# A change to a kernel

A Trainium2 kernel in raw Bass. Each change is traced through the code before it is run; then its result is given, and at the end why.

## The inputs

From the reference program:

~~~python
kernel_name = 'mk_xattn_ffn_d2_seqx_r4_6bf1f6'
~~~

The reference program's inputs, by name, type and shape:

~~~text
x: float32 [16, 128, 512]
ctx_2048: float32 [16, 128, 512]
L0_xattn_Wi: float32 [1536, 16]
L0_xattn_bi: float32 [16]
L0_xattn_Wf: float32 [1536, 16]
L0_xattn_bf: float32 [16]
L0_xattn_ln_scale: float32 [512]
L0_ffn_rms_weight: float32 [512]
L0_ffn_router_w: float32 [512, 8]
L0_ffn_w_gate: float32 [8, 512, 256]
L0_ffn_w_up: float32 [8, 512, 256]
L0_ffn_w_down: float32 [8, 256, 512]
L0_ffn_sw_gate: float32 [512, 256]
L0_ffn_sw_up: float32 [512, 256]
L0_ffn_sw_down: float32 [256, 512]
L1_xattn_q_w: float32 [512, 2048]
L1_xattn_q_b: float32 [2048]
L1_xattn_k_w: float32 [512, 2048]
L1_xattn_k_b: float32 [2048]
L1_xattn_v_w: float32 [512, 2048]
L1_xattn_v_b: float32 [2048]
L1_xattn_ki_w: float32 [512, 2048]
L1_xattn_ki_b: float32 [2048]
L1_xattn_vi_w: float32 [512, 2048]
L1_xattn_vi_b: float32 [2048]
L1_xattn_o_w: float32 [2048, 512]
L1_xattn_o_b: float32 [512]
L1_xattn_nq_s: float32 [2048]
L1_xattn_nkt_s: float32 [2048]
L1_xattn_nki_s: float32 [2048]
L1_ffn_weight: float32 [512, 512]
L1_ffn_bias: float32 [512]
~~~

## The kernel

This version passes the check below. Parts that the changes do not touch are left out, as marked.

~~~python
from contextlib import ExitStack
import numpy as np
import concourse.bass as bass
from concourse import mybir
F32 = mybir.dt.float32
F32R = mybir.dt.float32r
BF16 = mybir.dt.bfloat16
U32 = mybir.dt.uint32
ALU = mybir.AluOpType
ACT = mybir.ActivationFunctionType
AX = mybir.AxisListType.X
P = 128
B, S, D = 16, 128, 512
# ... lines 14 to 16 left out
G = B // GB
# ... lines 18 to 22 left out
H1, DH1 = 16, 128
INNER = H1 * DH1
# ... lines 25 to 38 left out
        self.eng, self.sem, self.base, self.done, self.i, self.per = eng, sem, 0, 0, 0, 0
# ... lines 40 to 48 left out
class Phase:
# ... lines 50 to 66 left out
    def sem(self, name):
        self.sems.append(self.nc.alloc_semaphore(name=f"{self.name}_{name}"))
        return self.sems[-1]
    def hold(self, eng, sem):
        eng.sem_inc(sem, 1)
# ... lines 72 to 79 left out
class RowStats:
# ... lines 81 to 96 left out
    def root(self, act):
        act.wait_ge(self.aggregated, 1)
        self.nc.scalar.activation(self.K.rstd[:], self.K.mv[:, :, 1], ACT.Sqrt, bias=self.K.eps5[:, 0:1]
# ... lines 100 to 118 left out
def values_and_gates(nc, K, M, A, E1, x_split, lead, trail, a, v_dram, tail_dram, split_dram, xn_dram, ct_dram, g_dram):
    with Phase(nc, "values") as ph:
        sb, sem = ph.sb, ph.sem
        QUADS = H1 // 4
        FOURS = [(q, g) for q in range(QUADS) for g in range(G) if (q, g) not in DEFERRED + [TAIL] + LAST_LATE]
        OF = [(q, g * GB + b) for q, g in FOURS for b in range(GB)]
        UNITS = len(OF)
        OPENS = [OF.index((q, 0)) for q in range(QUADS)] + [UNITS]
# ... lines 127 to 129 left out
        GATES = [18 + (UNITS - 13 - 18) // 3 * g for g in range(G)]
# ... lines 131 to 133 left out
        raw = A.gmax[:, 2:4, :].rearrange("p k n -> p (k n)").rearrange("p (c n) -> p c n", c=C)
# ... lines 135 to 137 left out
        out = [sb("out", [P, 4, GB, DH1]), A.out]
# ... lines 139 to 143 left out
        bias = sb("bias", [64, 1])
# ... lines 145 to 158 left out
        turned, lead_done, trail_done, plain_done = sem("turned"), sem("lead_done"), sem("trail_done"), sem("plain_done")
        wl_done, wt_done = sem("wl_done"), sem("wt_done")
        product, even_done, odd_done = sem("product"), sem("even_done"), sem("odd_done")
# ... lines 162 to 172 left out
        ps = K.ps
# ... lines 174 to 176 left out
        def _(sp):
# ... lines 178 to 201 left out
            sp.dma_start(bias[0:H0, :], a["L0_xattn_bi"].rearrange("(h a) -> h a", a=1)).then_inc(gates_loaded, 16)
            sp.dma_start(bias[32:32 + H0, :], a["L0_xattn_bf"].rearrange("(h a) -> h a", a=1)).then_inc(gates_loaded, 16)
# ... lines 204 to 212 left out
            for u in range(UNITS):
# ... lines 214 to 220 left out
                if u % 4 == 2 and u >= 6 and u < 6 + 4 * G:
                    g = (u - 6) // 4
                    sp.wait_ge(trail_done, (g + 1) * C)
# ... lines 224 to 267 left out
        def _(pool):
            own = Own(pool, own_pool)
            nc.gpsimd.memset(w_gate[:], 0.0)
            nc.gpsimd.memset(bias[:], 0.0).then_inc(cleared, 1)
# ... lines 272 to 275 left out
            for q in range(1, QUADS):
                pool.wait_ge(raw_loaded, 16 * q)
                if q > 1:
                    pool.wait_ge(product, OPENS[q - 1])
# ... lines 280 to 291 left out
        def _(act):
# ... lines 293 to 296 left out
            def turn_plain(t):
# ... lines 298 to 300 left out
                act.wait_ge(trail_done, t + 1)
# ... lines 302 to 311 left out
            for u in range(UNITS):
                if u + C < G * C:
                    turn_lead(u + C)
                if u % 2 == 0:
                    room(act, u)
                    act.wait_ge(product, u + 1)
# ... lines 318 to 327 left out
                for g in range(G):
# ... lines 329 to 340 left out
                    if at == 5:
# ... lines 342 to 355 left out
                        nc.scalar.activation(fa, fa, ACT.Ln, bias=1.0).then_inc(sp_done, 1)
# ... lines 357 to 367 left out
        def _(dve):
            own = Own(dve, own_dve)
            def turn_trail(t):
                g, c = divmod(t, C)
                dve.wait_ge(lead_done, t + 1)
                nc.vector.tensor_tensor(trail[:, c, g * N:(g + 1) * N], ps[:, bank(t), :],
                                        lead[:, c, g * N:(g + 1) * N].bitcast(F32), ALU.subtract).then_inc(trail_done, 1)
# ... lines 375 to 392 left out
            def open_gates(g):
# ... lines 394 to 396 left out
                nc.vector.scalar_tensor_tensor(irow[:], ps[0:32, 6, :], bias[0:32, :], part[0:32, :], ALU.add, ALU.add)
                nc.vector.scalar_tensor_tensor(part[32:64, :], ps[32:64, 6, :], bias[32:64, :], part[32:64, :], ALU.add,
# ... lines 399 to 420 left out
            for u in range(UNITS):
                if u + C < G * C:
                    turn_trail(u + C)
                if u % 2 == 1:
                    room(dve, u)
                    dve.wait_ge(product, u + 1)
# ... lines 427 to 460 left out
        def _(pe):
            def turn(t):
# ... lines 463 to 465 left out
                if t >= C:
                    last = t - C if t < C + 2 else t - 2
                    pe.wait_ge(trail_done, last + 1)
# ... lines 469 to 473 left out
            def unit(u):
# ... lines 475 to 477 left out
                if q == 0 and b % GB == 0:
                    pe.wait_ge(trail_done, (b // GB + 1) * C)
# ... lines 480 to 485 left out
                ins.then_inc(product, 1)
            def turn_x(g, c):
# ... lines 488 to 493 left out
                else:
                    pe.wait_ge(trail_done, G * C)
# ... lines 496 to 530 left out
            for u in range(UNITS):
# ... lines 532 to 547 left out
        ins = three_passes(nc, ps[:, TAIL_BANKS[b], :], split[:, 1, 0, c, rows], split[:, 1, 1, c, rows], tail_w[:, 0, c],
                           tail_w[:, 1, c], c == 0, c == C - 1)
    return ins
def heads_and_keys(nc, K, M, A, E1, tail_dram, tail_w, tail_v, ctx_dram, ln_scale, xn_dram, ct_dram, g_dram, split_dram, w_dram, b_dram, k_dram, rk):
    PER = H0
# ... lines 553 to 557 left out
    UNITS = PER * G
    with Phase(nc, "heads") as ph:
        sb, sem = ph.sb, ph.sem
# ... lines 561 to 570 left out
        raw = sb("raw", [P, 2, C, 2 * P])
# ... lines 572 to 589 left out
        product, key_done, ksq_done, total_blank, total_done = (
            sem("product"), sem("key_done"), sem("ksq_done"), sem("total_blank"), sem("total_done"))
# ... lines 592 to 594 left out
        def after(g, n):
            if n < PER:
                return g, n
            return ((g + 1) % G if isinstance(g, int) else within(nc, (g + 1) & (G - 1), G - 1)), n - PER
        def half(g):
            return g % 2 if isinstance(g, int) else within(nc, g & 1, 1)
        def raw_heads(g):
            return hraw[:, bass.ds(half(g), 1)].rearrange("p a b h e -> p (a b h) e")
        def lagging(g, n, step):
            q, m = divmod(n, PER)
            if not isinstance(g, int) or 0 <= (g + q) * PER + m < UNITS:
# ... lines 606 to 614 left out
        def from_unit(g, m, least):
            return not isinstance(g, int) or unit_number(g, m) >= least
# ... lines 617 to 620 left out
        EARLY = (G - 1) * GB
        block = ph.block()
        ps = K.ps
        @block.sync
        def _(sp):
# ... lines 626 to 654 left out
            def body(g, first, last=False):
                for n in range(PER):
# ... lines 657 to 677 left out
                    if n == LAG:
                        if not first:
                            sp.wait_ge(product, g * PER)
# ... lines 681 to 685 left out
                    if n == LAG and last:
# ... lines 687 to 691 left out
                        sp.dma_start(E1.wcol[:], E1.rms.rearrange("(c p) -> p c", p=P), allow_slow_non_contiguous=True
                                     ).then_inc(E1.small_loaded, 16)
                        sp.dma_start(E1.rw[:], E1.router.rearrange("(c p) e -> p c e", p=P)).then_inc(E1.small_loaded, 16)
# ... lines 695 to 701 left out
            for m in range(PER - LAG + 1, PER):
                if unit_number(G - 1, m) + 3 < UNITS:
# ... lines 704 to 706 left out
            sp.wait_ge(masked, UNITS + AHEAD)
            sp.wait_ge(dec_done, UNITS + 2)
# ... lines 709 to 717 left out
            sp.wait_ge(E1.small_loaded, 32)
            for k in range(2):
                sp.wait_ge(raw_loaded[k], 16 * (UNITS // 4))
# ... lines 721 to 726 left out
        def _(pool):
            pool.sem_inc(norm_done, FIRST)
            pool.sem_inc(res_done, FIRST)
# ... lines 730 to 738 left out
            def value(g, count, b):
                if b == 0:
                    pool.wait_ge(loaded_ctx, (count + 1) * GB * 16)
                    if not isinstance(g, int) or g > 1:
# ... lines 743 to 802 left out
            pool.wait_ge(product, (G - 1) * PER)
# ... lines 804 to 817 left out
        def _(act):
            nc.scalar.activation(K.scrap[:], K.ones[:, 0:1], ACT.Exp)
            def exp(g, n, first):
# ... lines 821 to 825 left out
                for b in range(GB):
                    ins = nc.scalar.activation(dec[:, n % 2, b], gmax[:, h // 2 % 4, h % 2 * N + b * S:h % 2 * N + (b + 1) * S],
                                               ACT.Exp, scale=-1.0,
                                               bias=M.nat[:, 0, bass.ds(g1, 1), b, h:h + 1].rearrange("p a h -> p (a h)"))
                ins.then_inc(dec_done, 1)
            def pair(g, k):
                act.wait_ge(pv, g * PER + 2 * k + 2)
                if k == 0 and not (isinstance(g, int) and g == 0):
# ... lines 834 to 849 left out
            def deviation(g):
                act.wait_ge(var_done, g + 1)
                nc.scalar.activation(small[:, 4], small[:, 3], ACT.Sqrt, bias=K.eps6[:, 0:1]).then_inc(std_done, 1)
            def weight_lead(g, m):
                act.wait_ge(raw_loaded[m // 2 % 2], (g * (PER // 4) + m // 4 + 1) * 16)
                if from_unit(g, m, 2):
                    act.wait_ge(product, unit_number(g, m) - 1)
# ... lines 857 to 859 left out
            def keep_key(g, m):
                u = unit_number(g, m)
                if isinstance(g, int) and u == 0:
                    act.wait_ge(kbias_loaded, 16)
                act.wait_ge(product, u + 1)
# ... lines 865 to 867 left out
                nc.scalar.activation(key[:, m % 2, :], ps[:, 6 + m % 2, :], ACT.Identity, bias=kbias[:, m:m + 1]
# ... lines 869 to 872 left out
                nc.scalar.activation(ksq[:, m % 2, :], ps[:, 6 + m % 2, :], ACT.Square, bias=kbias[:, m:m + 1]
# ... lines 874 to 902 left out
            for m in range(PER - LAG, PER + 1):
# ... lines 904 to 909 left out
                if m == PER - LAG + 6:
                    deviation(last)
                    act.wait_ge(early_agg, 1)
                    nc.scalar.activation(K.rstd[:, 0:EARLY], K.mv[:, 0:EARLY, 1], ACT.Sqrt, bias=K.eps5[:, 0:1]
                                         ).then_inc(early_root, 1)
                if m == PER:
                    act.wait_ge(early_ms, 1)
                    nc.scalar.activation(msq[:], msq[:], ACT.Sqrt, bias=K.eps6[:, 0:1]).then_inc(early_rms, 1)
            def keep_tail(b):
                act.wait_ge(tail_product, b + 1)
                if b == 0:
                    act.wait_ge(wt_done, UNITS)
# ... lines 922 to 925 left out
            nc.scalar.activation(rk[:], ps[:, 2, 0:B], ACT.Sqrt, scale=1.0 / INNER, bias=K.eps6[:, 0:1]).then_inc(rk_done, 1)
            keep_tail(1)
            act.wait_ge(late_agg, 1)
            nc.scalar.activation(K.rstd[:, EARLY:], K.mv[:, EARLY:, 1], ACT.Sqrt, bias=K.eps5[:, 0:1]).then_inc(late_root, 1)
# ... lines 930 to 933 left out
            for k in range(2):
                act.wait_ge(key_stored[k], 16 * (UNITS // 2))
# ... lines 936 to 1061 left out
        def _(pe):
# ... lines 1063 to 1086 left out
            def keys(g, m):
                u = unit_number(g, m)
                if m == 0:
                    pe.wait_ge(split_loaded, (g + 1) * 2 * C * 16)
                pe.wait_ge(wt_done, u + 1)
                if from_unit(g, m, 2):
                    pe.wait_ge(ksq_done, u - 1)
                part = lambda k, c: split[:, bass.ds(half(g), 1), k, c, :].rearrange("p a n -> p (a n)")
                for c in range(C):
                    ins = three_passes(nc, ps[:, 6 + m % 2, :], wl[:, m % 2, c, :], wt[:, m % 2, c, :], part(0, c),
                                       part(1, c), c == 0, c == C - 1)
                ins.then_inc(product, 1)
            def body(g, first):
                for n in range(PER):
                    keys_at(g, n, 0, keys, first)
# ... lines 1102 to 1108 left out
            for m in range(PER - LAG, PER):
                keys(G - 1, m)
# ... lines 1111 to 1113 left out
            pe.wait_ge(total_done, UNITS)
# ... lines 1115 to 1120 left out
def mlstm(nc, K, E1, x_split, a, tail_dram, tail_w, tail_v, v_dram, split_dram, ct_dram, k_dram, rk):
    xn_dram = nc.dram_tensor("xn_turned", [C, P, T], F32).ap()
    g_dram = nc.dram_tensor("running_max", [H0 * T], F32).ap()
    with Phase(nc, "mlstm") as ph:
        M, A = Gates(), Ahead()
        M.nat = ph.sb("nat", [P, 2, G, GB, H0])
        A.ctx, A.kT = ph.sb("ctx", [P, GB, D]), ph.sb("kT", [P, C, N])
        A.q, A.gmax = ph.sb("q", [P, 2, N]), ph.sb("gmax", [P, 4, 2 * N])
        A.out = E1.raw[:, 0:4 * GB * DH1].rearrange("p (k b d) -> p k b d", k=4, b=GB)
        A.v_stored = ph.sem("v_stored")
        A.loaded_ctx = ph.sem("loaded_ctx")
        A.g_ring = [ph.sem(f"g_ring{k}") for k in range(4)]
        A.q_ring = [ph.sem(f"q_ring{k}") for k in range(2)]
        A.kT_ring = [ph.sem(f"kT_ring{c}") for c in range(C)]
# ... lines 1135 to 1140 left out
    sb, sem = ph.sb, ph.sem
# ... lines 1142 to 1146 left out
    both = sb("both", [P, B, E])
# ... lines 1148 to 1150 left out
    before = sb("before", [P, P])
# ... lines 1152 to 1185 left out
        own = Own(dve, own_dve)
# ... lines 1187 to 1246 left out
def first_ffn_operands(outer, inner, a):
    E1 = FirstFfn()
    E1.raw, E1.raw_loaded = outer.sb("raw", [P, SHARED]), outer.sem("raw_loaded")
# ... lines 1250 to 1254 left out
    E1.loaded, E1.small_loaded = inner.sem("loaded"), inner.sem("small_loaded")
# ... lines 1256 to 1258 left out
def turned_and_shared(nc, K, R, E1, tail_w, tail_v, v_dram, lead, trail, normal, logits, rows_dram, gate_up_dram, rk, rk_dram):
    UP, DOWN = C * F, 2 * C * F
    GU = C * 2 * F
    EARLY = (G - 1) * GB
    with Phase(nc, "shared") as ph:
        sb, sem = ph.sb, ph.sem
# ... lines 1265 to 1279 left out
        staged, turned, lead_done, trail_done = sem("staged"), sem("turned"), sem("lead_done"), sem("trail_done")
# ... lines 1281 to 1285 left out
        ps = K.ps
# ... lines 1287 to 1320 left out
        def _(act):
            act.wait_ge(ms_done, 1)
            nc.scalar.activation(square[:], square[:], ACT.Sqrt, bias=K.eps6[:, 0:1]).then_inc(rms_done, 1)
            act.wait_ge(E1.small_loaded, 32)
            nc.scalar.activation(rw[:, :, 0, :], E1.rw[:], ACT.Copy).then_inc(rw_lead, 1)
            def turned_rows(g, at):
                for c in chunks(g)[at]:
                    bank = ps[:, 4 * (g % 2) + c, :]
                    act.wait_ge(turned, through(g, c))
                    nc.scalar.activation(lead[:, c, g * N:(g + 1) * N], bank, ACT.Identity, scale=E1.wcol[:, c:c + 1]
# ... lines 1331 to 1334 left out
            def keep_logits(g):
                act.wait_ge(tail_stored, 16)
                act.wait_ge(upright, g + 1)
                nc.scalar.activation(logits[:, g * GB:(g + 1) * GB, :],
                                     logit_bank(g)[:, 0:GB * E].rearrange("p (b e) -> p b e", b=GB),
                                     ACT.Identity).then_inc(logit_done, 1)
# ... lines 1341 to 1357 left out
        def _(dve):
            own = Own(dve, own_late)
            late = slice(EARLY, B)
            own(nc.vector.reciprocal(K.rstd[:, late], K.rstd[:, late]))
            own(nc.vector.tensor_tensor(square[:], K.mv[:, late, 1], K.rstd[:, late], ALU.mult))
            nc.vector.tensor_tensor(square[:], square[:], K.rstd[:, late], ALU.mult).then_inc(ms_done, 1)
# ... lines 1364 to 1373 left out
            own(nc.vector.tensor_tensor(E1.scale[:, late], K.rstd[:, late], square[:], ALU.mult))
            stage_rows(1)
            nc.vector.tensor_tensor(fold[:], K.ident[0:2 * E, 0:E], K.ident[0:2 * E, E:2 * E], ALU.add).then_inc(fold_done, 1)
            dve.wait_ge(E1.small_loaded, 32)
            dve.wait_ge(rw_lead, 1)
            nc.vector.tensor_tensor(rw[:, :, 1, :], E1.rw[:], rw[:, :, 0, :].bitcast(F32), ALU.subtract).then_inc(rw_trail, 1)
            for g in range(G):
                for c in chunks(g):
                    cols = slice(g * N, (g + 1) * N)
                    dve.wait_ge(lead_done, through(g, c))
                    nc.vector.scalar_tensor_tensor(trail[:, c, cols], ps[:, 4 * (g % 2) + c, :], E1.wcol[:, c:c + 1],
                                                   lead[:, c, cols].bitcast(F32), ALU.mult, ALU.subtract
                                                   ).then_inc(trail_done, 1)
# ... lines 1387 to 1408 left out
        def _(act):
            for k in range(2):
                cols = slice(k * D, (k + 1) * D)
                act.wait_ge(trail_done, G * C)
# ... lines 1413 to 1449 left out
        def _(pe):
            def turn_rows(g, at):
                pe.wait_ge(staged, g + 1)
                for c in chunks(g)[at]:
                    if g >= 2:
                        pe.wait_ge(trail_done, through(g - 2, c))
# ... lines 1456 to 1461 left out
            def route(g):
                if g == 0:
                    pe.wait_ge(rw_trail, 1)
                for k, c in enumerate(chunks(g)):
                    cols, w = slice(g * N, (g + 1) * N), rw[:, c].rearrange("p k e -> p (k e)")
                    pe.wait_ge(trail_done, through(g, c))
# ... lines 1468 to 1510 left out
            pe.wait_ge(E1.small_loaded, 32)
# ... lines 1512 to 1523 left out
            pe.wait_ge(trail_done, G * C)
# ... lines 1525 to 1529 left out
def routed_experts(nc, K, R, E1, rows_dram, hid_dram, y_dram, weights, parked, parked_raw, ct_dram, v_w):
# ... lines 1531 to 1536 left out
    with Phase(nc, "routed") as ph:
        sb, sem = ph.sb, ph.sem
# ... lines 1539 to 1544 left out
        raw = [E1.raw[:, 0:GU], sb("raw", [P, GU])[:]]
# ... lines 1546 to 1566 left out
        turned, lead_done, trail_done = sem("turned"), sem("lead_done"), sem("trail_done")
# ... lines 1568 to 1575 left out
        ps = K.ps
# ... lines 1577 to 1583 left out
        def counts(t, least):
            return not isinstance(t[0], int) or number(t) >= least
# ... lines 1586 to 1603 left out
        def from_tile(t, least):
            return not isinstance(t[0], int) or tile_of(t) >= least
# ... lines 1606 to 1696 left out
        def _(act):
# ... lines 1698 to 1773 left out
            def second_slot(t):
# ... lines 1775 to 1777 left out
                if isinstance(t[0], int) and t == (0, 5):
# ... lines 1779 to 1790 left out
        def _(dve):
# ... lines 1792 to 1803 left out
            def trail_of(t):
# ... lines 1805 to 1809 left out
                ins.then_inc(trail_done, 1)
# ... lines 1811 to 1832 left out
            dve.sem_inc(ready, FIRST)
# ... lines 1834 to 1865 left out
        def _(pe):
            def expert_of(t):
                return pe.value_load(R.expert[0:1, bass.ds(number(t), 1)], min_val=0, max_val=E - 1)
            def turn_rows(t):
                n, par = number(t), t[1] % 2
                pe.wait_ge(h_loaded[par], pair(t) * 16 + 16)
                if counts(t, 2):
                    pe.wait_ge(trail_done, n - 1)
# ... lines 1874 to 1876 left out
            def gate_up(t, e):
                n, par = number(t), t[1] % 2
                pe.wait_ge(ready, e + 1)
                pe.wait_ge(trail_done, n + 1)
# ... lines 1881 to 1942 left out
def queries(nc, K, R, A, L, parked, wo, q_ahead, y_dram, w_dram, b_dram, q_dram, v_dram, rstd, tern_w, tern_dram):
    W2 = 2 * P
    FIRST_HEADS = 8
    EARLY = FIRST_HEADS // 2
    HEADS_RING = 3
    RING = 4
    with Phase(nc, "queries") as ph:
        sb, sem = ph.sb, ph.sem
# ... lines 1951 to 1956 left out
        head = sb("head", [P, HEADS_RING, N])
# ... lines 1958 to 1961 left out
        raw = [sb("raw", [P, C, W2])[:], A.rkb[:].rearrange("p k n -> p (k n)").rearrange("p (c n) -> p c n", c=C)]
        wl = sb("wl", [P, EARLY, C, W2], F32R)
        bias = sb("bias", [P, H1])
# ... lines 1965 to 1967 left out
        raw_loaded, bias_loaded = [sem("raw_loaded0"), sem("raw_loaded1")], sem("bias_loaded")
# ... lines 1969 to 1972 left out
        turned, lead_done, trail_done = sem("turned"), sem("lead_done"), sem("trail_done")
        wl_done, wt_done, product, head_done, sq_done, total_done = (
            sem("wl_done"), sem("wt_done"), sem("product"), sem("head_done"), sem("sq_done"), sem("total_done"))
        q_stored = [sem(f"q_stored{k}") for k in range(HEADS_RING)]
        tern_loaded, abs_done, tern_sum, scaled, edged, low_done, tern_done, tern_turned, tern_copied, tern_stored = (
            sem("tern_loaded"), sem("abs_done"), sem("tern_sum"), sem("scaled"), sem("edged"), sem("low_done"),
# ... lines 1979 to 1991 stand in the diff
        def trail(g, c):
            return rows_split[:, g, 1, c, :]
        UNITS = [(h, g) for g in range(G) for h in range(FIRST_HEADS)]
        UNITS += [(h, g) for h in range(FIRST_HEADS, H1 - 4) for g in range(G)]
        UNITS += [(h, g) for g in range(G) for h in range(H1 - 4, H1)]
        SUMMED = {len(UNITS) - 4 * (G - 1 - g) + 2: g for g in range(G - 1)}
        PAIRS = H1 // 2
        CUTS = {}
        for g in range(G - 1):
            through = max(u for u, (h, of) in enumerate(UNITS) if of == g) + 1
            CUTS[through], CUTS[through + 1] = (4 * g, 4 * g + 1), (4 * g + 2, 4 * g + 3)
        LAST = [max(u for u, (h, g) in enumerate(UNITS) if h // 2 == p) for p in range(PAIRS)]
        TURNS = {FIRST_HEADS * g + at: [(g + 1) * C + c for c in cs] for g in range(G - 1) for at, cs in ((5, (0, 1)), (6, (2, 3)))}
# ... lines 2005 to 2007 left out
        def _(sp):
# ... lines 2009 to 2013 left out
            sp.dma_start(bias[:], b_dram.rearrange("(h p) -> p h", p=P), allow_slow_non_contiguous=True).then_inc(bias_loaded, 16)
            def load_ahead(kind):
                for tile, rows_in, by_element, late in A.loads:
                    if late == kind:
                        sp.dma_start(tile, rows_in, allow_slow_non_contiguous=by_element
                                     ).then_inc(ahead_loaded if kind else small_loaded, 16)
# ... lines 2020 to 2030 left out
            for u, (h, g) in enumerate(UNITS):
# ... lines 2032 to 2050 left out
                if u == 54:
                    sp.wait_ge(wt_done, 2 * PAIRS)
                    load_ahead(3)
                    sp.wait_ge(product, LAST[5] + 1)
                    for k in range(HEADS_RING):
                        sp.wait_ge(q_stored[k], 16 * len(range(k, 4, HEADS_RING)))
                    for j in range(4):
                        sp.dma_start(q_ahead[:, j, :], q_dram[j, :, 0:N]).then_inc(q_loaded, 16)
                sp.wait_ge(head_done, u + 1)
                sp.dma_start(q_dram[h, :, g * N:(g + 1) * N], head[:, u % HEADS_RING, :]).then_inc(q_stored[u % HEADS_RING], 16)
            sp.wait_ge(small_loaded, 16 * sum(late == 0 for *_, late in A.loads))
            sp.wait_ge(ahead_loaded, 16 * sum(late > 0 for *_, late in A.loads))
            sp.wait_ge(wo_loaded, 16 * len(A.pieces))
            sp.wait_ge(q_loaded, 16 * 4)
            for k in range(HEADS_RING):
                sp.wait_ge(q_stored[k], 16 * len(range(k, len(UNITS), HEADS_RING)))
        @block.gpsimd
        def _(pool):
            for b in range(B):
                if b >= RING:
                    pool.wait_ge(acc_done, b - RING + 1)
                for j in range(2):
                    nc.gpsimd.indirect_dma_start(
                        out=y[:, b % RING, j, :], out_offset=None, in_=y_dram,
                        in_offset=bass.IndirectOffsetOnAxis(ap=R.slot[:, j, b:b + 1], axis=0)
                    ).then_inc(fetched[b % RING], 16)
            for p in range(EARLY, PAIRS):
                pool.wait_ge(raw_loaded[p % 2], 16 * (p // 2 + 1))
                pool.wait_ge(product, LAST[p - EARLY] + 1)
# ... lines 2080 to 2083 left out
            pool.wait_ge(small_loaded, 16 * sum(late == 0 for *_, late in A.loads))
            for b in range(B):
                pool.wait_ge(product, BIASED + b)
# ... lines 2087 to 2090 left out
        def _(act):
# ... lines 2092 to 2097 left out
            def root(g):
                act.wait_ge(aggregated, g + 1)
                nc.scalar.activation(K.rstd[:, g * GB:(g + 1) * GB], K.mv[:, g * GB:(g + 1) * GB, 1], ACT.Sqrt,
                                     bias=K.eps5[:, 0:1]).then_inc(rooted, 1)
            def turn_lead(t):
                g, c = divmod(t, C)
                act.wait_ge(turned, t + 1)
                nc.scalar.activation(lead(g, c), ps[:, bank(t), :], ACT.Copy).then_inc(lead_done, 1)
            def keep_late(n):
                i, b = LATE[n]
                if n:
                    act.wait_ge(late_product, n)
                nc.scalar.activation(values[i][:, :, b, :], ps[:, LATE_BANKS[n % 4], :].rearrange("p (h e) -> p h e", h=4), ACT.Copy
                                     ).then_inc(late_kept, 1)
            keep_late(0)
            weight_lead(0)
            weight_lead(1)
            for n in range(1, 5):
                keep_late(n)
            root(0)
            for n in range(5, BEFORE_TURN):
                keep_late(n)
            for t in range(C):
                turn_lead(t)
            weight_lead(2)
            for n in range(BEFORE_TURN, len(LATE)):
                keep_late(n)
            weight_lead(3)
# ... lines 2126 to 2135 stand in the diff
                                     ).then_inc(sq_done, 1)
                if u % FIRST_HEADS == 3 and u // FIRST_HEADS + 1 < G:
                    root(u // FIRST_HEADS + 1)
                for t in TURNS.get(u, ()):
                    turn_lead(t)
                for i in CUTS.get(u, ()):
                    act.wait_ge(wo_loaded, 16 * len(A.pieces))
                    nc.scalar.activation(wo[:, i, 0], A.raw[:, i], ACT.Copy).then_inc(wo_lead, 1)
                if u == 33:
# ... lines 2145 to 2151 left out
            nc.scalar.activation(rstd[:], ps[:, 6, 0:B], ACT.Sqrt, scale=1.0 / INNER, bias=K.eps6[:, 0:1]
                                 ).then_inc(std_done, 1)
        @block.vector
        def _(dve):
# ... lines 2156 to 2190 left out
            def turn_trail(t):
                g, c = divmod(t, C)
                dve.wait_ge(lead_done, t + 1)
                nc.vector.tensor_tensor(trail(g, c), ps[:, bank(t), :], lead(g, c).bitcast(F32), ALU.subtract
                                        ).then_inc(trail_done, 1)
            def add_square(u):
                h, g = UNITS[u]
# ... lines 2198 to 2201 left out
                else:
                    dve.wait_ge(total_done, max(v for v in range(u) if UNITS[v][1] == g) + 1)
                    nc.vector.tensor_tensor(t, t, sq[:, u % 2, :], ALU.add).then_inc(total_done, 1)
            weight_trail(0)
            weight_trail(1)
            for b in range(GB):
                add_expert_rows(b)
            normalise(0)
            for t in range(C):
# ... lines 2211 to 2221 stand in the diff
                for t in TURNS.get(u, ()):
                    turn_trail(t)
                for i in CUTS.get(u, ()):
                    dve.wait_ge(wo_lead, i + 1)
                    nc.vector.tensor_tensor(wo[:, i, 1], A.raw[:, i], wo[:, i, 0].bitcast(F32), ALU.subtract
                                            ).then_inc(wo_trail, 1)
# ... lines 2228 to 2236 left out
                    nc.vector.tensor_scalar(low, tern, edge[:, 1:2], None, ALU.is_lt).then_inc(low_done, 1)
                if u == 37:
                    dve.wait_ge(low_done, 1)
                    nc.vector.scalar_tensor_tensor(tern, tern, edge[:, 0:1], low, ALU.is_gt, ALU.subtract
                                                   ).then_inc(tern_done, 1)
# ... lines 2242 to 2247 stand in the diff
            def turn(t):
                g, c = divmod(t, C)
                pe.wait_ge(staged, g + 1)
                if t >= C:
                    pe.wait_ge(trail_done, t - C + 1 if t < C + 2 else t - 1)
# ... lines 2253 to 2265 left out
            for n in range(1, BEFORE_TURN):
# ... lines 2267 to 2269 left out
            for n in range(BEFORE_TURN, len(LATE)):
                late_unit(n)
            def group_sums(g):
                pe.wait_ge(total_done, max(v for v, unit in enumerate(UNITS) if unit[1] == g) + 1)
                for b in range(g * GB, (g + 1) * GB):
                    ins = nc.tensor.matmul(ps[:, 6, b:b + 1], total[:, b * S:(b + 1) * S], K.ones[:, 0:1],
                                           start=True, stop=True)
                return ins
# ... lines 2278 to 2284 stand in the diff
                else:
# ... lines 2286 to 2291 stand in the diff
                for t in TURNS.get(u, ()):
                    turn(t)
                if u == 34:
                    pe.wait_ge(abs_done, 1)
                    nc.tensor.matmul(ps[:, 6, 0:1], K.ones[:], rows[:], start=True, stop=True).then_inc(tern_sum, 1)
# ... lines 2297 to 2310 left out
def attend_weights(ph, o_w, o_b, v_b, nq, nk, k_dram, v_dram, rk_dram):
    A = Weights()
    A.raw = ph.sb("raw", [P, H1, D])
    A.kcol, A.qcol, A.vbias = (ph.sb(n, [P, H1]) for n in ("kcol", "qcol", "vbias"))
    A.obias = ph.sb("obias", [P, D])
    A.rkb = ph.sb("rkb", [P, 2, N])
    A.k, A.v = ph.sb("k", [P, 4, N]), ph.sb("v", [P, 4, GB, DH1])
    A.pieces = [(A.raw[:, 2 * k:2 * k + 2], o_w[2 * k * P:2 * (k + 1) * P, :].rearrange("(h p) d -> p h d", p=P))
                for k in range(H1 // 2)]
    A.loads = [(A.obias[:], o_b.partition_broadcast(P), False, 0),
               (A.rkb[:, 0, :], rk_dram[0:N].partition_broadcast(P), False, 3),
               (A.k[:], k_dram[0:4, :, 0:N].rearrange("h p t -> p h t"), False, 2),
               (A.v[:].rearrange("p h b e -> p h (b e)"), v_dram[0:4, :, 0:GB, :].rearrange("h l b e -> l h (b e)"), False, 2)]
    A.loads += [(t[:], d.rearrange("(h p) -> p h", p=P), True, 0) for t, d in ((A.kcol, nk), (A.qcol, nq), (A.vbias, v_b))]
    return A
def attend_and_last(nc, K, A, L, wo, q_ahead, q_dram, k_dram, v_dram, rq, rk_dram, tern_dram, out):
    QUADS = H1 // 4
    IT = G * QUADS
    EARLY = (G - 1) * GB
    with Phase(nc, "attend") as ph:
        sb, sem = ph.sb, ph.sem
        raw = A.raw
        ol, kn, tern_bias = sb("ol", [P, 2, 4, N], F32R), sb("kn", [P, 2, N]), sb("tern_bias", [P, D])
# ... lines 2334 to 2340 left out
        kcol, qcol, vbias, obias = A.kcol, A.qcol, A.vbias, A.obias
        rkb = A.rkb
# ... lines 2343 to 2351 left out
        col_done = sem("col_done")
        CUT = H1 - 4
        kn_done, scores, max_done, exp_done, sum_done, prob_done = (
            sem("kn_done"), sem("scores"), sem("max_done"), sem("exp_done"), sem("sum_done"), sem("prob_done"))
# ... lines 2356 to 2358 left out
        def group(it):
            return it >> 2 if isinstance(it, int) else within(nc, it >> 2, G - 1)
        def quad_of(it):
            return it & 3 if isinstance(it, int) else within(nc, it & 3, QUADS - 1)
        def half(g):
            return g % 2 if isinstance(g, int) else within(nc, g & 1, 1)
# ... lines 2365 to 2372 left out
        def ahead(it, par, j, d, step):
            q, k = divmod(j + d, 4)
            if not isinstance(it, int) or 0 <= it + q < IT:
# ... lines 2376 to 2380 left out
        tern_loaded, staged, rows_turned, lead_done, trail_done, product, y_done, stored = (
            sem("tern_loaded"), sem("staged"), sem("rows_turned"), sem("lead_done"), sem("trail_done"),
            sem("product"), sem("y_done"), sem("stored"))
        early, late = slice(0, EARLY), slice(EARLY, B)
        block = ph.block()
        ps = K.ps
        @block.sync
        def _(sp):
# ... lines 2389 to 2401 left out
            def load_rkb(g):
                sp.dma_start(rkb[:, bass.ds(half(g), 1), :].rearrange("p a n -> p (a n)"),
                             rk_dram[bass.ds(g * N, N)].partition_broadcast(P)).then_inc(rkb_loaded, 16)
            def loads(it):
                for j in range(4):
                    sp.wait_ge(kn_done, (it - 1) * 4 + j + 1)
# ... lines 2408 to 2410 left out
                    if not (isinstance(i, int) and i == 0):
# ... lines 2412 to 2415 left out
                    if not (isinstance(i, int) and i == 0):
# ... lines 2417 to 2420 left out
            for it in range(1, QUADS):
                loads(it)
            with sp.Fori(1, G) as g:
                loads(g * QUADS)
                load_rkb(within(nc, (g + 1) & (G - 1), G - 1))
                for it in range(1, QUADS):
                    loads(g * QUADS + it)
            sp.wait_ge(scores, (IT - 2) * 4 + 4)
            load_q(IT - 1, 3)
            for j in range(1, 4):
                sp.wait_ge(mixed, (IT - 2) * 4 + j + 1)
                load_v(IT - 1, j)
            sp.wait_ge(rkb_loaded, 16 * G)
            sp.dma_start(tern_bias[:], L.bias_dram.partition_broadcast(P)).then_inc(tern_bias_loaded, 16)
            sp.wait_ge(scores, IT * 4)
            sp.dma_start(ternT.rearrange("p c d -> p (c d)").bitcast(F32), tern_dram).then_inc(tern_loaded, 16)
# ... lines 2437 to 2441 left out
        def _(pool):
            pool.sem_inc(wo_ready, QUADS - 1)
# ... lines 2444 to 2449 left out
            pool.sem_inc(wo_ready, 1 + IT - QUADS)
# ... lines 2451 to 2462 left out
        def _(act):
            for first in (exp_done, probT_done,):
                act.sem_inc(first, FIRST)
            nc.scalar.activation(K.scrap[:], K.ones[:, 0:1], ACT.Exp)
            def softmax(it, j):
# ... lines 2468 to 2470 left out
                for b in range(GB):
                    ins = nc.scalar.activation(prob[:, j % 2, b, :], ps[:, j % 2, b * S:(b + 1) * S], ACT.Exp,
                                               bias=row[:, j % 2, 1, b:b + 1], scale=rq[:, bass.ds(g * GB + b, 1)],
# ... lines 2474 to 2478 left out
            def head(it, par, j):
                act.wait_ge(mixed, it * 4 + j + 1)
                ph.hold(act, held_act)
                nc.scalar.activation(ol[:, par, j, :], ps[:, 4 + j % 2, :], ACT.Identity,
                                     bias=vbias[:, bass.ds(quad_of(it) * 4 + j, 1)]).then_inc(ol_done, 1)
            def weight_lead(i):
                nc.scalar.activation(wol[:, i], raw[:, i], ACT.Copy).then_inc(wol_done, 1)
            def body(it, par):
                for j in range(4):
                    ahead(it, par, j, 1, lambda i, p, k: softmax(i, k))
                    ahead(it, par, j, -1, head)
                    turned(it, j)
                    if isinstance(it, int) and it == 1:
# ... lines 2492 to 2495 left out
            nc.scalar.activation(K.rstd[:, early], K.mv[:, early, 1], ACT.Sqrt, bias=K.eps5[:, 0:1]).then_inc(early_root, 1)
            head(IT - 1, 1, 3)
            act.wait_ge(shifted, 1)
            act.wait_ge(wo_ready, QUADS)
            for b in range(EARLY):
                nc.scalar.activation(L.normal[:, b, :], K.x[:, b, :], ACT.Identity, scale=K.rstd[:, b:b + 1],
                                     bias=L.shift[:, b:b + 1]).then_inc(normal_done, 1)
# ... lines 2503 to 2507 left out
            act.wait_ge(late_agg, 1)
            nc.scalar.activation(K.rstd[:, late], K.mv[:, late, 1], ACT.Sqrt, bias=K.eps5[:, 0:1]).then_inc(late_root, 1)
            for g in range(1, G):
                leads(g)
        @block.vector
# ... lines 2513 to 2520 stand in the diff
                if j == 0 and not (isinstance(it, int) and it < QUADS):
                    dve.wait_ge(rkb_loaded, group(it) * 16)
                nc.vector.scalar_tensor_tensor(kn[:, j % 2, :], k[:, j, :], kcol[:, bass.ds(quad_of(it) * 4 + j, 1)],
                                               rkb[:, bass.ds(half(group(it)), 1), :].rearrange("p a n -> p (a n)"), ALU.mult, ALU.mult).then_inc(kn_done, 1)
            def peak(it, j):
# ... lines 2526 to 2550 left out
            def body(it, par):
                for j in range(4):
                    ahead(it, par, j, -6, lambda i, p, k: add(i, k))
                    ahead(it, par, j, 3, lambda i, p, k: keys(i, k))
# ... lines 2555 to 2557 left out
                    if isinstance(it, int) and it >= IT - 2:
                        slot = (it - IT + 2) * 4 + j
                        if slot < 6:
                            for b in (2 * slot, 2 * slot + 1):
                                row_stats.batch(b)
                        if slot == 6:
                            dve.wait_ge(row_stats.summed, EARLY)
# ... lines 2565 to 2572 stand in the diff
            peak(0, 1)
            blocks(dve, body)
            rest(IT - 1, 1, 3)
            dve.wait_ge(early_root, 1)
            own(nc.vector.reciprocal(K.rstd[:, early], K.rstd[:, early]))
            nc.vector.scalar_tensor_tensor(L.shift[:], K.mv[:, early, 0], -1.0, K.rstd[:, early], ALU.mult, ALU.mult
                                           ).then_inc(shifted, 1)
            add(IT - 2, 2)
            add(IT - 2, 3)
            def trails(g):
                for c in range(C):
                    dve.wait_ge(lead_done, g * C + c + 1)
                    nc.vector.tensor_tensor(trail[:, g, c, :], ps[:, c, :], lead[:, g, c, :].bitcast(F32), ALU.subtract
                                            ).then_inc(trail_done, 1)
            def finish(g):
                for b in range(g * GB, (g + 1) * GB):
                    dve.wait_ge(product, b + 1)
# ... lines 2590 to 2603 left out
            nc.vector.reciprocal(K.rstd[:, late], K.rstd[:, late]).then_inc(late_inverted, 1)
# ... lines 2605 to 2615 left out
        def _(pe):
            for first in (final,):
                pe.sem_inc(first, FIRST)
            def n_before(it, j):
                return not isinstance(it, int) or it * 4 + j >= 2
            def score(it, j):
                if not (isinstance(it, int) and it == 0):
                    pe.wait_ge(q_ring[j], it * 16)
# ... lines 2624 to 2632 stand in the diff
                if n_before(it, j):
                    pe.wait_ge(probT_done, FIRST + it * 4 + j - 1)
                for b in range(GB):
                    ins = nc.tensor.transpose(ps[:, 2 + j % 2, b * S:(b + 1) * S], prob[:, j % 2, b, :], K.ident[:])
                ins.then_inc(prob_T, 1)
            def mix(it, j):
                pe.wait_ge(probT_done, FIRST + it * 4 + j + 1)
                if not (isinstance(it, int) and it == 0):
# ... lines 2641 to 2647 left out
            def output(it, par, b):
# ... lines 2649 to 2651 left out
                if not isinstance(it, int) or it * GB + b >= 2:
# ... lines 2653 to 2671 left out
            def turn_rows(g):
# ... lines 2673 to 2676 left out
                for c in range(C):
                    if g:
                        pe.wait_ge(trail_done, (g - 1) * C + c + 1)
# ... lines 2680 to 2683 left out
            def products(g):
                pe.wait_ge(trail_done, (g + 1) * C)
                for b in range(g * GB, (g + 1) * GB):
# ... lines 2687 to 2695 left out
                    ins.then_inc(product, 1)
# ... lines 2697 to 2714 left out
def two_layers(nc, a, out):
# ... lines 2716 to 2718 left out
    v_dram = nc.dram_tensor("v_heads", [H1, S, B, DH1], F32).ap()
# ... lines 2720 to 2729 left out
    tail_v = nc.alloc_sbuf_tensor_at("tail_v", [P, 4, GB, DH1], F32, offset=TAIL_V)
# ... lines 2731 to 2734 left out
    with ExitStack() as stack:
# ... lines 2736 to 2742 left out
        K.ps = stack.enter_context(nc.psum_tensor("banks", [P, 8, 512], F32))
# ... lines 2744 to 2760 left out
        L = LastWeights()
# ... lines 2762 to 2789 left out
~~~

## The check

Each version is built for the chip and then run in the instruction-level simulator with its race detector on. The run must end, and the outputs must be finite and agree with the reference within bounds. A version can fail by a data race, a semaphore race, a deadlock, NaN or inf, wrong values, a read of memory that it has not written, or a refusal by the build. The simulator fills memory that was never written with NaN and refuses most reads of bytes that still belong to an earlier tile.

## Change 1, to the kernel above

~~~diff
--- before.py
+++ after.py
@@ -1979,13 +1979,13 @@
             sem("tern_done"), sem("tern_turned"), sem("tern_copied"), sem("tern_stored"))
         small_loaded, wo_loaded, wo_lead, wo_trail, bias_done = (
             sem("small_loaded"), sem("wo_loaded"), sem("wo_lead"), sem("wo_trail"), sem("bias_done"))
-        q_loaded = sem("q_loaded")
+        q_loaded, col_done, kn_begun = sem("q_loaded"), sem("col_done"), sem("kn_begun")
         sums, std_done, rq_done, ahead_loaded = sem("sums"), sem("std_done"), sem("rq_done"), sem("ahead_loaded")
         late_product, late_kept, late_stored = sem("late_product"), sem("late_kept"), sem("late_stored")
         block = ph.block()
         ps = K.ps
         LATE = [(i, b) for i in range(len(DEFERRED)) for b in range(GB)]
-        BEFORE_TURN = 7
+        BEFORE_TURN = 8
         BIASED = 36
         def lead(g, c):
             return rows_split[:, g, 0, c, :]
@@ -2126,10 +2126,11 @@
             act.wait_ge(bias_loaded, 16)
             for u, (h, g) in enumerate(UNITS):
                 act.wait_ge(product, u + 1)
-                if u >= HEADS_RING:
-                    act.wait_ge(q_stored[u % HEADS_RING], 16 * (u // HEADS_RING))
-                nc.scalar.activation(head[:, u % HEADS_RING, :], ps[:, u % 4, :], ACT.Identity, bias=bias[:, h:h + 1]
-                                     ).then_inc(head_done, 1)
+                if u < len(UNITS) - 1:
+                    if u >= HEADS_RING:
+                        act.wait_ge(q_stored[u % HEADS_RING], 16 * (u // HEADS_RING))
+                    nc.scalar.activation(head[:, u % HEADS_RING, :], ps[:, u % 4, :], ACT.Identity, bias=bias[:, h:h + 1]
+                                         ).then_inc(head_done, 1)
                 if u >= 2:
                     act.wait_ge(total_done, u - 1)
                 nc.scalar.activation(sq[:, u % 2, :], ps[:, u % 4, :], ACT.Square, bias=bias[:, h:h + 1]
@@ -2211,11 +2212,32 @@
                 turn_trail(t)
             for p in range(2, EARLY):
                 weight_trail(p)
+            def keep_last(u):
+                h, _ = UNITS[u]
+                dve.wait_ge(product, u + 1)
+                dve.wait_ge(bias_loaded, 16)
+                dve.wait_ge(q_stored[u % HEADS_RING], 16 * (u // HEADS_RING))
+                nc.vector.tensor_scalar(head[:, u % HEADS_RING, :], ps[:, u % 4, :], bias[:, h:h + 1], None, ALU.add
+                                        ).then_inc(head_done, 1)
+            def first_keys():
+                dve.wait_ge(small_loaded, 16 * sum(late == 0 for *_, late in A.loads))
+                nc.vector.scalar_tensor_tensor(A.kcol[:], A.kcol[:], DH1 ** -0.5, A.qcol[:], ALU.mult, ALU.mult
+                                               ).then_inc(col_done, 1)
+                dve.wait_ge(col_done, 1)
+                dve.wait_ge(ahead_loaded, 16 * sum(late > 0 for *_, late in A.loads))
+                dve.wait_ge(wo_trail, 2)
+                for j in range(2):
+                    ins = nc.vector.scalar_tensor_tensor(A.raw[:, j, :], A.k[:, j, :], A.kcol[:, j:j + 1], A.rkb[:, 0, :],
+                                                         ALU.mult, ALU.mult)
+                ins.then_inc(kn_begun, 1)
             for u in range(len(UNITS)):
                 g, k = divmod(u, FIRST_HEADS)
                 ahead = g + 1 < G
                 if ahead and k < GB:
                     add_expert_rows((g + 1) * GB + k)
+                if u == len(UNITS) - 1:
+                    first_keys()
+                    keep_last(u)
                 add_square(u)
                 if ahead and k == GB - 1:
                     normalise(g + 1)
@@ -2242,6 +2264,7 @@
             dve.wait_ge(std_done, 1)
             nc.vector.reciprocal(rstd[:], rstd[:]).then_inc(rq_done, 1)
             dve.wait_ge(rq_done, 1)
+            dve.wait_ge(kn_begun, 1)
             dve.wait_ge(wo_trail, 4 * (G - 1))
         @block.tensor
         def _(pe):
@@ -2278,7 +2301,7 @@
             for u, (h, g) in enumerate(UNITS):
                 p = h // 2
                 pe.wait_ge(wt_done, 2 * p + 2)
-                if u < FIRST_HEADS * G and h == 0:
+                if u < FIRST_HEADS * G and h == 0 and g:
                     pe.wait_ge(trail_done, (g + 1) * C)
                 if u >= 4:
                     pe.wait_ge(sq_done, u - 3)
@@ -2286,6 +2309,8 @@
                     pe.wait_ge(late_kept, len(LATE) - 3 + LATE_BANKS.index(u))
                 w = slice(h % 2 * P, (h % 2 + 1) * P)
                 for c in range(C):
+                    if u == 0:
+                        pe.wait_ge(trail_done, c + 1)
                     ins = three_passes(nc, ps[:, u % 4, :], wl[:, p % EARLY, c, w], wt[:, p % EARLY, c, w], lead(g, c),
                                        trail(g, c), c == 0, c == C - 1)
                 ins.then_inc(product, 1)
@@ -2513,8 +2538,8 @@
         def _(dve):
             for first in (acc_done, ot_done,):
                 dve.sem_inc(first, FIRST)
+            dve.sem_inc(kn_done, 2)
             own = Own(dve, own_dve)
-            own(nc.vector.scalar_tensor_tensor(kcol[:], kcol[:], DH1 ** -0.5, qcol[:], ALU.mult, ALU.mult))
             def keys(it, j):
                 if not (isinstance(it, int) and it == 0):
                     dve.wait_ge(k_ring[j], it * 16)
@@ -2565,8 +2590,6 @@
                             for b in range(EARLY):
                                 ins = nc.vector.bn_aggr(K.mv[:, b, :], K.stats[:, b, :])
                             ins.then_inc(early_agg, 1)
-            keys(0, 0)
-            keys(0, 1)
             peak(0, 0)
             keys(0, 2)
             divide(0, 0)
@@ -2624,9 +2647,11 @@
                 pe.wait_ge(kn_done, it * 4 + j + 1)
                 if n_before(it, j):
                     pe.wait_ge(exp_done, FIRST + it * 4 + j - 1)
+                first_two = isinstance(it, int) and it == 0 and j < 2
+                keys = raw[:, j] if first_two else kn[:, j % 2]
                 for b in range(GB):
                     s = slice(b * S, (b + 1) * S)
-                    ins = nc.tensor.matmul(ps[:, j % 2, s], q[:, j, s], kn[:, j % 2, s], start=True, stop=True)
+                    ins = nc.tensor.matmul(ps[:, j % 2, s], q[:, j, s], keys[:, s], start=True, stop=True)
                 ins.then_inc(scores, 1)
             def turn_prob(it, j):
                 pe.wait_ge(prob_done, it * 4 + j + 1)
~~~

### Trace

1. The diff, in order.
 - `q_loaded, col_done, kn_begun`: two new semaphores in `queries`.
 - `BEFORE_TURN` goes from 7 to 8: one more late unit before the turns on PE and ACT.
 - ACT unit loop: the write of `head` is skipped at the last unit; Square stays.
 - DVE: `keep_last` (reads `ps[:, u % 4, :]`, writes `head`, increments `head_done`) and `first_keys` (writes `A.kcol` and `A.raw[:, 0:2]`), both called at the last unit.
 - DVE tail: a wait on `kn_begun`.
 - PE: at unit 0 the `trail_done` wait moves into the chunk loop.
 - `attend`: `sem_inc(kn_done, 2)` is added; the kcol scaling, `keys(0, 0)` and `keys(0, 1)` go; `score` reads `raw[:, j]` for it 0, j < 2.

2. Numbers. A bank holds 512 fp32, S = 128, and `GB * S` columns fill `ps[:, j % 2]`, so N = 512, GB = 4, G = 4. UNITS has 32 + 16 + 16 = 64 entries; the last is u = 63, h = 15, g = 3, PSUM bank 63 % 4 = 3, head slot 63 % 3 = 0.

3. `BEFORE_TURN`. PE runs late units 1..7, then the turns; ACT keeps 0..7, then turns 0..3. Both ranges use the same constant, so the order matches. `late_unit`, `bank` and the value of LATE_BANKS are left out. Turns 4 and 5 wait for trails 1 and 2, so they reuse the banks of turns 0 and 1. Nothing printed breaks here.

4. PE unit 0. Does chunk c read its operand too early? `turn_trail(c)` waits `lead_done >= c + 1` and then increments `trail_done` to c + 1, so `pe.wait_ge(trail_done, c + 1)` covers lead and trail of chunk c. After c = 3 the count is 4, the old C. Groups 1 to 3 keep their wait through `and g`. Whether bank 0 is also a turn bank is in left-out lines.

5. `first_keys`, waits and bytes. `small_loaded` is awaited at 4 × 16 = 64 (obias, kcol, qcol, vbias). `ahead_loaded` is awaited at 48 (rkb, k, v). `A.rkb` doubles as the weight buffer `raw[1]`; its load at u = 54 follows `sp.wait_ge(wt_done, 2 * PAIRS)`, so the conversions are over. SP reaches u = 54 without needing DVE's u = 63, so no cycle forms.
 `A.raw[:, 0]` and `[:, 1]` held output weights. ACT's lead reads precede DVE's trail reads through `wo_lead`, and `dve.wait_ge(wo_trail, 2)` closes the overwrite. Shapes are 512 columns throughout, with D = N. `col_done` orders the in-place kcol before its use as a scalar.

6. `attend`. `kn_done` starts at 2, so `score(0, 0)` (needs 1) and `score(0, 1)` (needs 2) proceed; their keys were written by DVE and awaited through `kn_begun` before `queries` ended. `keys(0, 2)` then makes 3 and overwrites no operand, since scores 0 and 1 read `raw`, not `kn`. SP's reload of k slots 0 and 1 needs `kn_done` 1 and 2; the old slots were last read in `queries`. Other uses of `raw` near the start of `attend` are partly left out. kcol is now scaled once, in the earlier phase.

7. `head_done` with two incrementers. Could DVE's increment satisfy SP's wait for 63 before ACT's unit 62? DVE reaches u = 63 after `add_square(62)`, which consumes `sq[:, 0, :]`; its wait on `sq_done` is in left-out lines, but some such wait must exist for the read of `sq`. ACT issues head 62 before Square 62, and ACT is strict FIFO. So the DVE increment comes after ACT's 63rd.
 The slot is safe too: `q_stored[0] >= 16 * 21 = 336` covers units 0, 3, ..., 60.

8. `keep_last` as an instruction: VectorE may read PSUM, with one PSUM tensor and an SBUF [P, 1] scalar; legal. The value is ps + bias, the same as Identity with bias.

9. Its neighbours on bank 3. Is DVE's read of `ps[:, 3, :]` ordered with ACT's Square of `ps[:, 3, :]` at u = 63?
 - ACT waits `product >= 64`, then `total_done >= 62`, then reads the whole bank 3, 128 partitions, and increments `sq_done`.
 - DVE waits `product >= 64`, `bias_loaded`, `q_stored[0] >= 336`, then reads the whole bank 3.
 `total_done >= 62` comes from `add_square(61)`, long before `keep_last`. ACT does not wait on `head_done`. The wait of `add_square(63)` for Square 63 follows `keep_last` in DVE's order. So no semaphore runs between the two reads in either direction.

10. Do they meet in time? Before unit 63's product ends, DVE has only `add_square(62)` and two 512-element operations, while PE runs twelve matmul passes (four chunks, three passes each). Both engines are then likely to sit on `product >= 64` and start together on bank 3. Before the change both reads were ACT instructions, in queue order.

11. Do two reads count? The Trainium skill's PSUM page states that any two different engines on one bank and quadrant at once raise PSUM_COLLISION, ScalarE read against VectorE read included, and that colliding readers mostly get wrong data. Elsewhere the kernel orders such pairs: `turn_trail` waits `lead_done` before reading the bank that `turn_lead` reads, though that wait also guards `lead`. No printed line orders the pair at u = 63.

12. Weighing. Space, counts, aliases and the `kn_done` handover close on printed lines, and no deadlock or uninitialised read appears. The finding is the pair of unordered reads of bank 3 at the last unit by ACT and DVE, which exists on every schedule as a missing order and probably as a true overlap. The remaining doubt is whether the detector counts a read against a read. The forecast is a PSUM bank conflict, reported as a data race.

Verdict before the run: it fails with a data race (chance of passing: 30 in 100).

### Result

The version failed with a data race.

~~~text
PsumBankConflict: PSUM bank conflict (core 0): DVE READ(banks) and the earlier Activation READ(banks) both use PSUM bank 3, partitions 0-31, and nothing orders them: the earlier instruction is Activation instruction #1308 and engine DVE is only synchronized with Activation instructions through #1307.
Prior Instruction I-12270 : ACT Activation wait:S[queries_total_done]>=62 out=[dt.float32@queries_sq_set+512:[[1024, 128], [1, 512]]] in=[dt.float32@banks_set+1536:[[4096, 128], [1, 512]], dt.float32@queries_bias_set+15:[[16, 128], [1, 1]], 1, 0] func=ActivationFunctionType.Square  update:S[queries_sq_done]++1
Current Instruction I-12713 : DVE TensorScalarPtr wait:S[queries_q_stored0]>=336 out=[dt.float32@queries_head_set:[[1536, 128], [1, 512]]] in=[dt.float32@banks_set+1536:[[4096, 128], [1, 512]], dt.float32@queries_bias_set+15:[[16, 128], [1, 1]]] op0=AluOpType.add reverse0=False op1=AluOpType.bypass reverse1=False apply_transpose=False is_tensor_scalar_addr=False is_scalar_tensor_tensor=False is_tensor_tensor_scan=False negate_second_output=False  update:S[queries_head_done]++1
~~~

## Trying a fix

Step 9 found it: the DVE `tensor_scalar` of `keep_last(63)` and ACT's Square, instruction #1308, both read bank 3; DVE is ordered only through ACT #1307. A repair can supply one direction. Waiting for `sq_done` at `u + 1` in `keep_last` does, leaving ACT's path untouched.

~~~diff
--- before.py
+++ after.py
@@ -2218,4 +2218,5 @@
                 dve.wait_ge(bias_loaded, 16)
                 dve.wait_ge(q_stored[u % HEADS_RING], 16 * (u // HEADS_RING))
+                dve.wait_ge(sq_done, u + 1)
                 nc.vector.tensor_scalar(head[:, u % HEADS_RING, :], ps[:, u % 4, :], bias[:, h:h + 1], None, ALU.add
                                         ).then_inc(head_done, 1)
~~~

Square 63 raises `sq_done` to 64, so DVE reads bank 3 after it. Square 63 needs only `product` 64 and `total_done` 62, which `add_square(61)` has already supplied, so no cycle forms. The DVE increment of `head_done` also follows ACT's 63rd. The remaining risk is a second fault in `attend`, where left-out lines may touch `raw` or `kn_done`; it looks small. Chance of passing: 86 in 100.

The patched version passed the check.

The run confirms that a wait for `sq_done` at 64 orders the bank 3 reads and that no further fault shows in `attend`; the patched version was not run on a chip. The patch cures the fault and keeps all of the change. It gives up any overlap of Square 63 with the `head` write on DVE. Making Square 63 wait for `head_done` at 64 would order the reads the other way; that is not tried.

## Why change 1 failed

The rule comes from the Trainium skill's PSUM page, and the message agrees: two engines may not access one bank and quadrant at once, reads against reads included. Before the change the Identity and the Square at u = 63 both stood on ACT, whose FIFO queue kept the two reads apart. The page measures error 1004 and mostly wrong read data, so a chip is harmed when the reads overlap; whether they would overlap in this kernel is not run.

The trace in hindsight. The forecast was right, and step 9 decided it. Step 10 is false in "DVE has only `add_square(62)` and two 512-element operations": `first_keys` issues three operations, the first scaling the 16 columns of `kcol`. Its claim that both engines would start together is a guess, since PE's pace rests partly on left-out lines; the finding does not need it. Step 7's `sq_done` wait and step 9's place for it inside `add_square` rest on left-out lines; the patched version has a printed wait for `sq_done` in `keep_last`, which also puts DVE's increment of `head_done` after ACT's 63rd. Step 12 says too much in "close on printed lines": steps 4 and 6 themselves leave the turn banks and other uses of `raw` open. The result settles step 12's doubt: the checker does count a read against a read. Step 7's 336 is confirmed by the message.

To carry over. When one of two reads of one PSUM bank and quadrant moves from ScalarE to VectorE, or the other way, look for a chain of waits that orders it with the read left behind: a shared wait on the matmul puts neither behind the other, and two reads conflict too.
